# A change to a kernel

A Trainium2 kernel in raw Bass. Each change is traced through the code before it is run; then its result is given, and at the end why.

## The inputs

From the reference program:

~~~python
kernel_name = 'mk_recurrent_d1_jaxref_r2_e43003'
_drawn_inputs = setup_inputs
def setup_inputs(seed: int=0):
    np.random.seed(seed)
    _w = jnp.asarray
    def _L0_attn_setup():
        import jax, jax.numpy as jnp
        import numpy as np
        B, C, L = (64, 256, 2048)
        key = jax.random.key(seed)
        x = jax.random.normal(key, (B, C, L), dtype=jnp.float32)
        return {'x': x}
    _L0_attn_in = _L0_attn_setup()
    def _L0_ffn_setup():
        import jax, jax.numpy as jnp
        import numpy as np
        def sparsemax(z):
            E = z.shape[-1]
            z_sorted = -jnp.sort(-z, axis=-1)
            z_cum = jnp.cumsum(z_sorted, axis=-1)
            k = jnp.arange(1, E + 1, dtype=z.dtype)
            support = 1.0 + k * z_sorted > z_cum
            k_z = jnp.sum(support, axis=-1, keepdims=True)
            tau_sum = jnp.take_along_axis(z_cum, k_z.astype(jnp.int32) - 1, axis=-1)
            tau = (tau_sum - 1.0) / k_z.astype(z.dtype)
            return jnp.maximum(z - tau, 0.0)
        key = jax.random.key(seed)
        ks = jax.random.split(key, 6)
        B, S, D_IN, D_OUT, E, R = (8, 1024, 2048, 2048, 8, 16)
        x = jax.random.normal(ks[0], (B, S, D_IN), dtype=jnp.float32)
        W_base = jax.random.normal(ks[1], (D_OUT, D_IN), dtype=jnp.float32) * D_IN ** (-0.5)
        b_base = jax.random.normal(ks[2], (D_OUT,), dtype=jnp.float32) * 0.01
        W_router = jax.random.normal(ks[3], (E, D_IN), dtype=jnp.float32) * D_IN ** (-0.5)
        b_router = jnp.zeros((E,), dtype=jnp.float32)
        lora_A = jax.random.normal(ks[4], (E, D_IN, R), dtype=jnp.float32) * D_IN ** (-0.5)
        lora_B = jnp.zeros((E, R, D_OUT), dtype=jnp.float32)
        return {'x': x, 'W_base': W_base, 'b_base': b_base, 'W_router': W_router, 'b_router': b_router, 'lora_A': lora_A, 'lora_B': lora_B}
    _L0_ffn_in = _L0_ffn_setup()
    _d = {'L0_attn_x': _L0_attn_in['x'], 'L0_ffn_W_base': _L0_ffn_in['W_base'], 'L0_ffn_b_base': _L0_ffn_in['b_base'], 'L0_ffn_W_router': _L0_ffn_in['W_router'], 'L0_ffn_b_router': _L0_ffn_in['b_router'], 'L0_ffn_lora_A': _L0_ffn_in['lora_A'], 'L0_ffn_lora_B': _L0_ffn_in['lora_B']}
    _x0 = _d['L0_attn_x']
    _d['L0_attn_x'] = jax.random.normal(jax.random.fold_in(jax.random.key(seed), 1), (2, 2048, 2048), dtype=_x0.dtype)
    del _x0
    return _d
def setup_inputs(seed=0):
    import zlib
    import numpy as np
    out = dict(_drawn_inputs(seed))
    spreads = {'L0_ffn_b_router': (0.0, 0.658), 'L0_ffn_lora_B': (0.0, 0.1)}
    factors = {'L0_ffn_b_base': 8.0}
    for name, (base, spread) in spreads.items():
        noise = np.random.default_rng([zlib.crc32(name.encode()), seed]).standard_normal(out[name].shape)
        drawn = base * np.exp(spread * noise) if base else spread * noise
        out[name] = jnp.asarray(drawn.astype(out[name].dtype))
    for name, factor in factors.items():
        out[name] = (out[name] * factor).astype(out[name].dtype)
    return out
~~~

## The kernel

This version passes the check below. Parts that the changes do not touch are left out, as marked.

~~~python
def build(nc, x, W, b_base, Wr, b_router, lora_A, lora_B, out, g_dram):
    from contextlib import ExitStack
    import concourse.bass as bass
    from concourse import mybir
    F32, F16, BF16, U32 = mybir.dt.float32, mybir.dt.float16, mybir.dt.bfloat16, mybir.dt.uint32
    ALU = mybir.AluOpType
    ACT = mybir.ActivationFunctionType
    AX = mybir.AxisListType
    ds = bass.ds
    P = 128
    _, C, L = x.shape
    O = W.shape[0]
    E, _, R = lora_A.shape
    ER = E * R
    KB = L // P
    CH = 512
    NQ = L // CH
    BPQ = CH // P
    HALF = KB // 2
    PAIRS = C // P
    AUG = ER + E
    XS = 2.0 ** 8
    EPS = 1e-5
    AHEAD = 1
    EXP = 1 << 23
    B_PAIRS = 8
    B_STATS = PAIRS // B_PAIRS
    D_STEPS = B_PAIRS
    D_PAIRS = (PAIRS - B_PAIRS) // D_STEPS
    B_TILES = 2 * B_PAIRS
    WT = O // P
    IT_A, IT_R, IT_AT, IT_W = 0, 1, 2, 3
    ITEMS = IT_W + WT
    G_X0 = 0
    G_A = G_X0 + 4
    G_X1 = G_A + 4
    G_AT = G_X1 + 4
    G_W = G_AT + 4
    G_X2 = G_W + 4 * WT
    TB = G_X2 - 4 * 2
    HB = TB - 4
    PX = 8
    xr = x.rearrange("b c l -> (b c) l")
    outr = out.rearrange("b c l -> (b c) l")
    with ExitStack() as ctx:
        def sb(name, shape, dt):
            return ctx.enter_context(nc.sbuf_tensor(name, shape, dt))
        def sem(name):
            return ctx.enter_context(nc.semaphore(name))
# ... lines 50 to 60 left out
        xc = sb("xc", [P, 2, CH], F32)
# ... lines 62 to 67 left out
        pair_tab = sb("pair_tab", [P, 2, 2, 2], F32)
        bn = sb("bn", [P, 2, NQ, 6], F32)
        mv = sb("mv", [P, 2, 2], F32)
        vare = sb("vare", [P, 2], F32)
# ... lines 72 to 102 left out
        xo = [work[:, (2 + k) * CH:(3 + k) * CH] for k in range(2)]
        na = [work[:, (4 + k) * CH:(5 + k) * CH] for k in range(2)]
        gx = [work[:, (6 + k) * CH:(7 + k) * CH] for k in range(2)]
        ones = sb("ones", [P, P], F32)
        zb = [ctx.enter_context(nc.psum_tensor(f"zb{k}", [P, CH], F32)) for k in range(4)]
        tp = [ctx.enter_context(nc.psum_tensor(f"tp{k}", [P, CH], F32)) for k in range(2)]
        hb = ctx.enter_context(nc.psum_tensor("hb", [P, CH], F32))
        hwb = ctx.enter_context(nc.psum_tensor("hwb", [P, CH], F32))
        dsum = hwb[:, P:P + 2 * KB]
        s_const = sem("s_const")
        s_bias = sem("s_bias")
        s_ident = sem("s_ident")
        s_x0 = sem("s_x0")
        s_item = [sem(f"s_item{k}") for k in range(4)]
        s_ag = sem("s_ag")
        s_l1 = sem("s_l1")
        s_scaled = sem("s_scaled")
        s_at = sem("s_at")
        s_diag = sem("s_diag")
        s_zused = sem("s_zused")
        s_rt = sem("s_rt")
        s_rhi = sem("s_rhi")
        s_row = sem("s_row")
        s_rowu = sem("s_rowu")
        s_var = sem("s_var")
        s_std = sem("s_std")
        s_rstd = sem("s_rstd")
        s_xc = [sem(f"s_xc{k}") for k in range(2)]
        s_xn = sem("s_xn")
        s_tp = sem("s_tp")
        s_hi = sem("s_hi")
        s_lo = sem("s_lo")
        s_h = sem("s_h")
        s_hw = sem("s_hw")
        s_hwtp = sem("s_hwtp")
        s_hwT = sem("s_hwT")
        s_z = sem("s_z")
        s_zb = sem("s_zb")
        s_g = sem("s_g")
        s_gst = [sem(f"s_gst{k}") for k in range(2)]
        s_xp = sem("s_xp")
        s_xnp = sem("s_xnp")
        s_acc0 = sem("s_acc0")
        s_acc = sem("s_acc")
        s_dsum = sem("s_dsum")
        s_d = sem("s_d")
        s_e = sem("s_e")
        s_fin = sem("s_fin")
        s_fl = [sem(f"s_fl{k}") for k in range(2)]
        s_nrm = sem("s_nrm")
        s_out = [sem(f"s_out{k}") for k in range(2)]
        TILES_D = 2 * D_PAIRS
        early = [("early", n, q) for n in range(2) for q in range(NQ)]
        units, per_tile = [], {}
        for t in range(TILES_D):
            share = [early.pop(0) for _ in range(2 * NQ // TILES_D)]
            per_tile[t] = []
            for group in (share[0:2], share[2:3], [("tile", t, 0)], [("tile", t, 1)], share[3:] + [("tile", t, 2)],
                          [("tile", t, 3)]):
                per_tile[t].append(range(len(units), len(units) + len(group)))
                units += group
        assert not early and len(units) == TILES_D * NQ + 2 * NQ
        UNITS = len(units)
        load_count, total = [], [0, 0]
        for k, u in enumerate(units):
            total[k % 2] += 48 if u[0] == "early" else 32
            load_count.append(total[k % 2])
        fin0 = 2
        def tile_of(i, t):
            return B_TILES + TILES_D * i + t, B_PAIRS + D_PAIRS * i + t // 2, t % 2
        def next_of(j, n):
            return (j, 1) if n == 0 else (j + 1, 0)
        def rows(n, j):
            return ds(j * P + n * C, P)
        def cols(q):
            return slice(q * CH, (q + 1) * CH)
        def unit_place(i, u):
            kind, t, q = u
            if kind == "early":
                return t, i, q, None
            T, j, n = tile_of(i, t)
            return n, j, q, T
        block = ctx.enter_context(nc.Block())
        @block.sync
        def _(sp):
            for n in range(2):
                sp.dma_start(raw0[n], xr[rows(n, 0), :]).then_inc(s_x0, 16)
            sp.dma_start(stage[IT_A].rearrange("p (e v) -> p e v", e=E),
                         lora_A.rearrange("e (p k) r -> p e (k r)", p=P)).then_inc(s_item[IT_A], 16)
            sp.dma_start(stage[IT_R][0:E, :], Wr).then_inc(s_item[IT_R], 16)
            def load_chunk(T, j, n, q, group=None):
                if group is not None:
                    sp.wait_ge(s_tp, group + 1)
                sp.dma_start(xc[:, q % 2, :], xr[rows(n, j), cols(q)]).then_inc(s_xc[q % 2], 16)
            def load_w(m):
                k = (IT_W + m) % 4
                sp.dma_start(stage[k], W[m * P:(m + 1) * P, :]).then_inc(s_item[k], 16)
            load_w(0)
            sp.wait_ge(s_ag, 1)
            load_w(1)
            sp.wait_ge(s_rt, 1)
            load_w(2)
            sp.dma_start(b_lora[:, :], lora_B.rearrange("e r o -> (e r) o")).then_inc(s_const, 16)
            sp.dma_start(bias_r[:, :], b_router.rearrange("(a e) -> a e", a=1).to_broadcast([P, E]))\
                .then_inc(s_const, 16)
            for m in range(3, WT):
                sp.wait_ge(s_tp, G_AT + 4 * (m - 2))
                load_w(m)
                if m == 4:
                    sp.dma_start(bias[:, :], b_base.rearrange("(a o) -> a o", a=1).to_broadcast([P, O]))\
                        .then_inc(s_bias, 16)
                    for q in range(2):
                        load_chunk(2, 1, 0, q)
            def load_pair(p, order):
                sp.wait_ge(s_acc, AHEAD + order)
                for n in range(2):
                    sp.dma_start(xp[n], xr[rows(n, p), :]).then_inc(s_xp, 16)
            for n in range(2):
                sp.wait_ge(s_tp, G_X2 - 4 * (2 - n))
                sp.dma_start(xp[n], xr[rows(n, 1), :]).then_inc(s_xp, 16)
            load_chunk(2, 1, 0, 2, G_X2)
            load_chunk(2, 1, 0, 3, G_X2 + 1)
            def load_next(T, i, n, qs):
                nj, nn = next_of(i, n)
                for q in qs:
                    load_chunk(T + 1, nj, nn, q, TB + 4 * (T + 1) + q - 2)
            def early_pair(i, first=False):
                for n in range(2):
                    T = 2 * i + n
                    if first and n == 0:
                        load_next(T, i, n, (0, 1))
                        load_pair(0, 1)
                        load_next(T, i, n, (2, 3))
                        load_pair(2, 2)
                    else:
                        load_pair(B_STATS * i + n, B_STATS * i + n)
                        load_next(T, i, n, range(NQ))
            early_pair(1, first=True)
            with sp.Fori(2, B_PAIRS) as i:
                early_pair(i)
            for k in range(2):
                sp.wait_ge(s_gst[k], AHEAD + 16 * B_TILES * 2)
            def load_unit(i, k, ahead=0):
                n, j, q, _ = unit_place(i, units[k])
                b = k % 2
                down = ahead * P
                sp.dma_start(xa[b], xr[down:, :][rows(n, j), cols(q)]).then_inc(s_fl[b], 16)
                sp.dma_start(xo[b], xr[down:, :][rows(1 - n, j), cols(q)]).then_inc(s_fl[b], 16)
                if units[k][0] == "early":
                    sp.dma_start(gx[b], g_dram[down:, :][ds(j * P + n * B_PAIRS * P, P), cols(q)])\
                        .then_inc(s_fl[b], 16)
            def store_unit(i, k, last):
                n, j, q, _ = unit_place(i, units[k])
                sp.wait_ge(s_fin, fin0 + UNITS * i + k + 1)
                sp.dma_start(outr[rows(n, j), cols(q)], na[k % 2]).then_inc(s_out[k % 2], 16)
                if k + 2 < UNITS:
                    load_unit(i, k + 2)
                elif not last:
                    load_unit(i, k + 2 - UNITS, 1)
            sp.wait_ge(s_fin, fin0)
            load_unit(0, 0)
            load_unit(0, 1)
            def final_step(i, last=False):
                for t in range(TILES_D):
                    T, j, n = tile_of(i, t)
                    nj, nn = next_of(j, n)
                    e0, e1, f0, f1, f2, f3 = per_tile[t]
                    def load_next(q):
                        if last and t == TILES_D - 1:
                            return
                        sp.wait_ge(s_tp, TB + PX + 4 * (T + 1) + q - 1)
                        sp.dma_start(xc[:, q % 2, :], xr[rows(nn, nj), cols(q)]).then_inc(s_xc[q % 2], 16)
                    load_next(2)
                    for k in e0:
                        store_unit(i, k, last)
                    load_next(3)
                    for k in e1:
                        store_unit(i, k, last)
                    for group in (f0, f1, f2, f3):
                        for k in group:
                            store_unit(i, k, last)
            with sp.Fori(0, D_STEPS - 1) as i:
                final_step(i)
            final_step(D_STEPS - 1, last=True)
            for k in range(2):
                sp.wait_ge(s_out[k], AHEAD + 16 * D_STEPS * UNITS // 2)
        @block.gpsimd
        def _(pool):
            nc.gpsimd.memset(ident[:, :], 0.0).then_inc(s_ident, 1)
            nc.gpsimd.memset(ones[:, :], 1.0).then_inc(s_ident, 1)
            nc.gpsimd.memset(one8[:, :], 1.0).then_inc(s_ident, 1)
            for e in range(E):
                nc.gpsimd.memset(kio[:, e:e + 1], float(e + 1)).then_inc(s_ident, 1)
            for s in (s_hw, s_hwT, s_hwtp, s_z, s_acc, *s_gst, *s_out):
                nc.gpsimd.nop().then_inc(s, AHEAD)
            for tab in (mean, rs):
# ... lines 299 to 302 left out
            for n in range(2):
                pool.wait_ge(s_tp, G_X2 - 4 * n)
                nc.gpsimd.memset(acc[n], 0.0).then_inc(s_acc0, 1)
        IDENT = 6 + E
        def item_dst(w, a, m, q):
            if m >= IT_W:
                return w[:, 4 * q:4 * q + 4, (m - IT_W) * P:(m - IT_W + 1) * P]
            return a[:, 4 * q:4 * q + 4, 0:ER]
        def item_group(m):
            return G_AT if m == IT_AT else G_W + 4 * (m - IT_W)
        def x_group(T):
            return (G_X0, G_X1, G_X2)[T]
        @block.scalar
        def _(act):
            def row_sums(m, halves=(0, 1)):
                np_ = E if m == IT_R else P
                if 0 in halves:
                    if m == IT_AT:
                        act.wait_ge(s_at, 1)
                    else:
                        act.wait_ge(s_item[m % 4], 16 * (m // 4 + (m % 4 != IT_AT)))
                for h in halves:
                    part = slice(h * HALF, (h + 1) * HALF)
                    if m == IT_AT:
                        spare = a_lo[:, part, 0:ER]
                    else:
                        at = (m - IT_W if m >= IT_W else WT - 1) * P
                        spare = w_lo[0:np_, part, at:at + P]
                    nc.scalar.activation(spare, stage[m % 4][0:np_, :].rearrange("p (k c) -> p k c", k=KB)[:, part, :],
                                         ACT.Abs, accum_out=l1[0:np_, h, m:m + 1]).then_inc(s_l1, 1)
            def root():
                nc.scalar.activation(std[:, :], vare[:, :], ACT.Sqrt).then_inc(s_std, 1)
            def evacuate(dst, bank, group):
                act.wait_ge(s_tp, group + 1)
                nc.scalar.activation(dst, tp[bank][:, :].rearrange("p (k r) -> p k r", k=4), ACT.Copy)\
                    .then_inc(s_hi, 1)
            def item_hi(m):
                for q in range(4):
                    evacuate(item_dst(w_hi, a_hi, m, q), q % 2, item_group(m) + q)
                    if q % 2 == 1 and m + 2 < ITEMS:
                        row_sums(m + 2, (q // 2,))
            def hi_part(n, q, group):
                evacuate(xt_hi[:, n, 4 * q:4 * q + 4, :], q % 2, group)
            def hwT_out(T, n):
                act.wait_ge(s_hwtp, AHEAD + T + 1)
                nc.scalar.activation(hwT[:, n, :], hwb[0:ER, 0:P], ACT.Copy).then_inc(s_hwT, 1)
            def silu(count, b):
                act.wait_ge(s_zb, count + 1)
                nc.scalar.activation(zs[:, b, :], zs[:, b, :], ACT.Silu).then_inc(s_g, 1)
            def store_g(count, b, n, j, q):
                act.wait_ge(s_g, count + 1)
                act.dma_start(g_dram[ds(j * P + n * B_PAIRS * P, P), cols(q)], zs[:, b, :]).then_inc(s_gst[b], 16)
            act.wait_ge(s_var, 1)
            root()
            row_sums(IT_R)
            act.wait_ge(s_rt, 1)
            nc.scalar.activation(a_hi[:, :, ER:AUG], hb[:, 0:P].rearrange("p (k e) -> p k e", e=E), ACT.Copy)\
                .then_inc(s_rhi, 1)
            for q in range(4):
                hi_part(0, q, G_X0 + q)
            row_sums(IT_W)
            for q in range(4):
                hi_part(1, q, G_X1 + q)
            row_sums(IT_AT)
            item_hi(IT_AT)
            for m in range(IT_W, ITEMS):
                item_hi(m)
                c, place = divmod(m - IT_W - 4, 4)
                if c == 0 and place < 2:
                    hwT_out(place, place)
                if c >= 1 and place < 2:
                    silu(2 * (c - 1) + place, place)
                    store_g(2 * (c - 1) + place, place, place, 0, c - 1)
            def pair_root(p):
                act.wait_ge(s_var, p + 1)
                root()
            def pair_norm(order, scale=r2, offset=std):
                for n in range(2):
                    nc.scalar.activation(xp[n], xp[n], ACT.Identity, scale=scale[:, n:n + 1],
                                         bias=offset[:, n:n + 1]).then_inc(s_xnp, 1)
            pair_root(1)
            for n in range(2):
                silu(4 + n, n)
                store_g(4 + n, n, n, 0, 2)
            act.wait_ge(s_rstd, 2)
            pair_norm(0)
            act.wait_ge(s_z, AHEAD + 7)
            for q in range(4):
                hi_part(0, q, G_X2 + q)
            for n in range(2):
                silu(6 + n, n)
                store_g(6 + n, n, n, 0, 3)
            def early_tile(i, n, first=False, last=False):
                T = 2 * i + n
                p = B_STATS * i + n
                def hi(q):
                    hi_part(1 - n, q, TB + 4 * (T + 1) + q)
                def norm_stats():
                    pair_root(p)
                    act.wait_ge(s_rstd, p + 1)
                    pair_norm(p)
                if first:
                    act.wait_ge(s_z, AHEAD + 4 * T)
                    hi(0)
                    act.wait_ge(s_xp, 64)
                    pair_norm(1, rstd[:, :, 0], nmr[:, :, 0])
                else:
                    norm_stats()
                    act.wait_ge(s_z, AHEAD + 4 * T)
                    hi(0)
                hi(1)
                hwT_out(T, n)
                if last:
                    act.wait_ge(s_d, 1)
                    nc.scalar.activation(ex[:, :], ex[:, :], ACT.Exp).then_inc(s_e, 1)
                hi(2)
                if last:
                    load_ahead(i + 1, n, 0)
                silu(4 * T, 0)
                silu(4 * T + 1, 1)
                store_g(4 * T, 0, n, i, 0)
                store_g(4 * T + 1, 1, n, i, 1)
                hi(3)
                if last:
                    load_ahead(i + 1, n, 1)
                silu(4 * T + 2, 0)
                store_g(4 * T + 2, 0, n, i, 2)
                if first:
                    norm_stats()
                silu(4 * T + 3, 1)
                store_g(4 * T + 3, 1, n, i, 3)
            def load_ahead(j, n, q):
                act.dma_start(xc[:, q, :], xr[rows(n, j), cols(q)]).then_inc(s_xc[q], 16)
            early_tile(1, 0, first=True)
            early_tile(1, 1)
            with act.Fori(2, B_PAIRS - 1) as i:
                for n in range(2):
                    early_tile(i, n)
            early_tile(B_PAIRS - 1, 0)
            early_tile(B_PAIRS - 1, 1, last=True)
            def norm_unit(i, k):
                n, j, q, _ = unit_place(i, units[k])
                b = k % 2
                act.wait_ge(s_fl[b], total[b] * i + load_count[k])
                act.wait_ge(s_out[b], AHEAD + 16 * (UNITS // 2 * i + k // 2))
                f = pair_tab[:, 0 if units[k][0] == "early" else 1]
                nc.scalar.activation(na[b], xa[b], ACT.Identity, scale=f[:, 0, n:n + 1], bias=f[:, 1, n:n + 1])
                nc.scalar.activation(xo[b], xo[b], ACT.Identity, scale=f[:, 0, 1 - n:2 - n],
                                     bias=f[:, 1, 1 - n:2 - n]).then_inc(s_nrm, 1)
            def pair_columns(slot, j):
                act.drain()
                nc.scalar.copy(pair_tab[:, slot, 0, :], rstd[:, :, ds(j, 1)].rearrange("p n a -> p (n a)"))
                nc.scalar.copy(pair_tab[:, slot, 1, :], nmr[:, :, ds(j, 1)].rearrange("p n a -> p (n a)"))
                act.drain()
            def final_step(i, last=False):
                pair_columns(0, i)
                for t in range(TILES_D):
                    T, j, n = tile_of(i, t)
                    if n == 0:
                        pair_columns(1, j)
                    e0, e1, f0, f1, f2, f3 = per_tile[t]
                    def norms(group):
                        for k in group:
                            norm_unit(i, k)
                    def hi(q):
                        if last and t == TILES_D - 1:
                            return
                        hi_part(1 - n, q, TB + PX + 4 * (T + 1) + q)
                        if q >= 2 and not (last and t >= TILES_D - 2):
                            load_ahead(j + 1, n, q - 2)
                    norms(e0)
                    act.wait_ge(s_z, AHEAD + 4 * T)
                    hi(0)
                    norms(e1)
                    hi(1)
                    hwT_out(T, n)
                    norms(f0)
                    silu(4 * T, 0)
                    silu(4 * T + 1, 1)
                    hi(2)
                    norms(f1)
                    hi(3)
                    silu(4 * T + 2, 0)
                    norms(f2)
                    silu(4 * T + 3, 1)
                    norms(f3)
            with act.Fori(0, D_STEPS - 1) as i:
                final_step(i)
            final_step(D_STEPS - 1, last=True)
        @block.vector
        def _(dve):
            v = nc.vector
            def row_stats(src):
                for n in range(2):
                    for q in range(NQ):
                        v.bn_stats(bn[:, n, q, :], src[n][:, cols(q)])
                dve.drain()
                for n in range(2):
                    v.bn_aggr(mv[:, n, :], bn[:, n, :, :])
                dve.drain()
                v.tensor_scalar(vare[:, :], mv[:, :, 1], EPS, None, ALU.add).then_inc(s_var, 1)
            def row_tables(j, count):
                dve.wait_ge(s_std, count)
                v.reciprocal(r2[:, :], std[:, :])
                dve.drain()
                v.scalar_tensor_tensor(out=std[:, :], in0=mv[:, :, 0], scalar=-1.0, in1=r2[:, :],
                                       op0=ALU.mult, op1=ALU.mult)
                v.tensor_copy(mean[:, :, ds(j, 1)].rearrange("p n a -> p (n a)"), mv[:, :, 0])
                v.tensor_scalar(rs[:, :, ds(j, 1)].rearrange("p n a -> p (n a)"), r2[:, :], XS, None, ALU.mult)
                v.tensor_copy(rstd[:, :, ds(j, 1)].rearrange("p n a -> p (n a)"), r2[:, :])
                dve.drain()
                v.tensor_copy(nmr[:, :, ds(j, 1)].rearrange("p n a -> p (n a)"), std[:, :]).then_inc(s_rstd, 1)
            def scale_of(m):
                np_ = E if m == IT_R else P
                one = slice(m, m + 1)
                dve.wait_ge(s_l1, 2 * {IT_R: 1, IT_W: 2, IT_AT: 3}.get(m, m))
                v.tensor_scalar(l1[0:np_, 0, one], l1[0:np_, 0, one], l1[0:np_, 1, one], 2.0 ** -100, ALU.add, ALU.max)
                dve.drain()
                v.tensor_scalar(eb[0:np_, one], l1[0:np_, 0, one].bitcast(U32), 0xFF * EXP, None, ALU.bitwise_and)
                dve.drain()
                v.tensor_scalar(sc[0:np_, one], eb[0:np_, one], -1.0, float((2 * 127 + 14) * EXP), ALU.mult, ALU.add)
                v.tensor_scalar(us[0:np_, one], eb[0:np_, one], float(-(14 + 8) * EXP), None, ALU.add)
                dve.drain()
                v.tensor_scalar(isc[0:np_, one], sc[0:np_, one].bitcast(F32), XS, None, ALU.mult)
            def scale_half(m, h):
                np_ = E if m == IT_R else P
                half = stage[m % 4][0:np_, h * L // 2:(h + 1) * L // 2]
                v.tensor_scalar(half, half, sc[0:np_, m:m + 1].bitcast(F32), None, ALU.mult).then_inc(s_scaled, 1)
            def scale_item(m):
                scale_of(m)
                scale_half(m, 0)
                scale_half(m, 1)
            def norm_raw(n, q):
                v.tensor_scalar(xc[:, q % 2, :], raw0[n][:, cols(q)], mean[:, n, 0:1], rs[:, n, 0:1],
                                ALU.subtract, ALU.mult).then_inc(s_xn, 1)
            def norm_chunk(T, j, n, q):
                dve.wait_ge(s_xc[q % 2], 16 * (2 * (T - 2) + q // 2 + 1))
                v.tensor_scalar(xc[:, q % 2, :], xc[:, q % 2, :], mean[:, n, ds(j, 1)], rs[:, n, ds(j, 1)],
                                ALU.subtract, ALU.mult).then_inc(s_xn, 1)
            def split(dst, hi, bank, count):
                dve.wait_ge(s_hi, count)
                v.tensor_tensor(dst, tp[bank][:, :].rearrange("p (k r) -> p k r", k=4), hi, ALU.subtract)\
                    .then_inc(s_lo, 1)
            def lo_part(n, q, count):
                split(xt_lo[:, n, 4 * q:4 * q + 4, :], xt_hi[:, n, 4 * q:4 * q + 4, :], q % 2, count)
            def item_lo(m, between):
                for q in range(4):
                    split(item_dst(w_lo, a_lo, m, q), item_dst(w_hi, a_hi, m, q), q % 2, item_group(m) + q + 1 - 4)
                    if q < 3 and m + 1 < ITEMS:
                        scale_of(m + 1) if q == 0 else scale_half(m + 1, q - 1)
                    for slot, work_, *args in between:
                        if slot == q:
                            work_(*args)
            def build_diag(slot, columns):
                for a, (col, np_) in enumerate(columns):
                    v.tensor_scalar(slot[0:np_, a * P:a * P + np_], ident[0:np_, 0:np_], col, None, ALU.mult)
                dve.drain()
                v.memset(sp_n[:, :], 0.0).then_inc(s_diag, 1)
            def build_rows(c):
                if c:
                    dve.wait_ge(s_row, 2 * c + 1)
                for k, table in enumerate((us[:, :].bitcast(F32), isc[:, :])):
                    build_diag(diag[k], [(table[:, IT_W + 4 * c + a:IT_W + 4 * c + a + 1], P) for a in range(4)])
            def read_rows(c):
                dve.wait_ge(s_row, 2 * c + 2)
                v.tensor_copy(unscale[:, cols(c)], hwb[:, :]).then_inc(s_rowu, 1)
                dve.wait_ge(s_row, 2 * c + 3)
                v.tensor_tensor(b_lora[:, cols(c)], b_lora[:, cols(c)], hb[:, :], ALU.mult).then_inc(s_rowu, 1)
# ... lines 571 to 608 left out
            def mix_h(T):
                dve.wait_ge(s_h, T + 1)
                dve.wait_ge(s_hwtp, AHEAD + T)
                v.tensor_tensor(haug[:, :], hb[:, 0:AUG], unscale_aug[:, :], ALU.mult)
                dve.drain()
                v.tensor_tensor(sp_z[:, :], haug[:, ER:AUG], bias_r[:, :], ALU.add)
                dve.drain()
                v.max(sp_s[:, :], sp_z[:, :])
                dve.drain()
                v.tensor_tensor_scan(sp_c[:, :], one8[:, :], sp_s[:, :], 0.0, ALU.mult, ALU.add)
                v.tensor_tensor(sp_k[:, :], sp_s[:, :], kio[:, :], ALU.mult)
                dve.drain()
                v.scalar_tensor_tensor(out=sp_u[:, :], in0=sp_k[:, :], scalar=1.0, in1=sp_c[:, :],
                                       op0=ALU.add, op1=ALU.is_gt, accum_out=sp_n[:, 0:1])
                dve.drain()
                v.scalar_tensor_tensor(out=sp_v[:, :], in0=sp_s[:, :], scalar=1.0, in1=sp_u[:, :],
                                       op0=ALU.mult, op1=ALU.mult, accum_out=sp_n[:, 1:2])
                v.reciprocal(sp_n[:, 2:3], sp_n[:, 0:1])
                dve.drain()
                v.tensor_scalar(sp_n[:, 3:4], sp_n[:, 1:2], -1.0, sp_n[:, 2:3], ALU.add, ALU.mult)
                dve.drain()
                v.tensor_scalar(sp_w[:, :], sp_z[:, :], sp_n[:, 3:4], 0.0, ALU.subtract, ALU.max)
                dve.drain()
                v.tensor_tensor(hw[:, :].rearrange("p (e r) -> p e r", e=E),
                                haug[:, 0:ER].rearrange("p (e r) -> p e r", e=E),
                                sp_w[:, :].rearrange("p (e a) -> p e a", a=1).to_broadcast([P, E, R]),
                                ALU.mult).then_inc(s_hw, 1)
            def z_out(chunks):
                for count, bank, q, b in chunks:
                    dve.wait_ge(s_z, AHEAD + count + 1)
                    v.tensor_tensor(zs[:, b, :], zb[bank][:, :], unscale[:, cols(q)], ALU.mult).then_inc(s_zused, 1)
                dve.drain()
                for count, bank, q, b in chunks:
                    v.tensor_tensor(zs[:, b, :], zs[:, b, :], bias[:, cols(q)], ALU.add).then_inc(s_zb, 1)
            def first_z_out(c, n):
                if c == 0 and n == 0:
                    dve.wait_ge(s_bias, 16)
                if c:
                    dve.wait_ge(s_gst[n], AHEAD + 16 * c)
                z_out([(2 * c + n, 2 * (c % 2) + n, c, n)])
            def g_stored(T, q):
                dve.wait_ge(s_gst[q % 2], AHEAD + 16 * (2 * T + q // 2))
            dve.wait_ge(s_const, 32)
            for m in range(IT_W, ITEMS):
                c, place = divmod(m - IT_W - 4, 4)
                between = []
                if c == 0 and place < 2:
                    between.append((1, mix_h, place))
                if c >= 1 and place < 2:
                    between.append((1, first_z_out, c - 1, place))
                if place == 2:
                    between.append((3, build_rows, c + 1))
                if place == 3:
                    between.append((3, read_rows, c + 1))
                item_lo(m, between)
            def pair_stats(p, order):
                dve.wait_ge(s_xp, 32 * order + 32)
                row_stats(xp)
                row_tables(p, p + 1)
            def pair_sums(order, half):
                part = slice(half * 1024, half * 1024 + 1024)
                if half == 0:
                    dve.wait_ge(s_xnp, 2 * order + 2)
                v.tensor_tensor(dtmp, xp[1][:, part], xp[0][:, part], ALU.subtract)
                dve.drain()
                v.tensor_tensor(xp[0][:, part], xp[0][:, part], dtmp, ALU.mult)
                v.tensor_tensor(xp[1][:, part], xp[1][:, part], dtmp, ALU.mult)
                dve.drain()
                v.tensor_tensor(acc[0][:, part], acc[0][:, part], xp[0][:, part], ALU.add)
                last = v.tensor_tensor(acc[1][:, part], acc[1][:, part], xp[1][:, part], ALU.subtract)
                if half == 1:
                    dve.drain()
                    v.memset(sp_v[:, :], 0.0).then_inc(s_acc, 1)
            pair_stats(1, 0)
            dve.drain()
            norm_chunk(2, 1, 0, 0)
            norm_chunk(2, 1, 0, 1)
            first_z_out(2, 0)
            first_z_out(2, 1)
            dve.wait_ge(s_acc0, 2)
            pair_sums(0, 0)
            lo_part(0, 0, HB + 4 * 2 + 1)
            norm_chunk(2, 1, 0, 2)
            lo_part(0, 1, HB + 4 * 2 + 2)
            norm_chunk(2, 1, 0, 3)
            pair_sums(0, 1)
            lo_part(0, 2, HB + 4 * 2 + 3)
            lo_part(0, 3, HB + 4 * 2 + 4)
            first_z_out(3, 0)
            first_z_out(3, 1)
            def exponents():
                dve.wait_ge(s_dsum, 1)
                v.tensor_scalar(dcol[:, :], dsum, float(C) ** -0.5, None, ALU.mult)
                dve.drain()
                v.tensor_scalar(ex[:, 0:2 * KB], dcol[:, :], 0.0, -1.0, ALU.max, ALU.mult)
                dve.drain()
                v.tensor_tensor(ex[:, 2 * KB:4 * KB], dcol[:, :], ex[:, 0:2 * KB], ALU.add).then_inc(s_d, 1)
            def p_columns():
                dve.wait_ge(s_e, 1)
                v.tensor_tensor(dcol[:, :], ex[:, 0:2 * KB], ex[:, 2 * KB:4 * KB], ALU.add)
                dve.drain()
                v.reciprocal(dcol[:, :], dcol[:, :])
                dve.drain()
                v.tensor_tensor(dcol[:, :], dcol[:, :], ex[:, 2 * KB:4 * KB], ALU.mult)
                dve.drain()
            def p_row(g):
                dve.wait_ge(s_tp, TB + 4 * (B_TILES + 1) + g + 1)
                v.tensor_copy(prow[g // NQ][:, cols(g % NQ)], tp[g % 2][:, :]).then_inc(s_lo, 1)
            def p_rows():
                for g in range(2 * NQ):
                    if g >= 2:
                        p_row(g - 2)
                    for a in range(BPQ):
                        v.tensor_scalar(diag[g % 2][:, a * P:(a + 1) * P], ident[:, :],
                                        dcol[:, BPQ * g + a:BPQ * g + a + 1], None, ALU.mult)
                    dve.drain()
                    v.memset(sp_n[:, :], 0.0).then_inc(s_diag, 1)
                p_row(2 * NQ - 2)
                p_row(2 * NQ - 1)
                dve.drain()
                v.memset(sp_n[:, :], 0.0).then_inc(s_fin, fin0)
                dve.drain()
            def early_tile(i, n, first=False, last=False):
                T = 2 * i + n
                nj, nn = next_of(i, n)
                p = B_STATS * i + n
                order = 1 if first else p
                def lo(q):
                    lo_part(nn, q, HB + 4 * (T + 1) + q + 1)
                mix_h(T)
                norm_chunk(T + 1, nj, nn, 0)
                norm_chunk(T + 1, nj, nn, 1)
                if not first:
                    pair_stats(p, p)
                    dve.drain()
                    pair_sums(order, 0)
                lo(0)
                norm_chunk(T + 1, nj, nn, 2)
                if first:
                    pair_sums(order, 0)
                pair_sums(order, 1)
                lo(1)
                norm_chunk(T + 1, nj, nn, 3)
                if last:
                    exponents()
                lo(2)
                if last:
                    p_columns()
                g_stored(T, 0)
                g_stored(T, 1)
                z_out([(4 * T, 0, 0, 0), (4 * T + 1, 1, 1, 1)])
                lo(3)
                if last:
                    p_rows()
                    for q in range(2):
                        norm_chunk(T + 2, i + 1, n, q)
                g_stored(T, 2)
                z_out([(4 * T + 2, 2, 2, 0)])
                if first:
                    pair_stats(p, p)
                    dve.drain()
                    pair_sums(p, 0)
                    pair_sums(p, 1)
                g_stored(T, 3)
                z_out([(4 * T + 3, 3, 3, 1)])
            early_tile(1, 0, first=True)
            early_tile(1, 1)
            with dve.Fori(2, B_PAIRS - 1) as i:
                for n in range(2):
                    early_tile(i, n)
            early_tile(B_PAIRS - 1, 0)
            early_tile(B_PAIRS - 1, 1, last=True)
            def finish(i, k):
                kind, _t, _q = units[k]
                n, j, q, T = unit_place(i, units[k])
                b = k % 2
                dve.wait_ge(s_nrm, UNITS * i + k + 1)
                v.tensor_tensor(xo[b], xo[b], na[b], ALU.subtract)
                dve.drain()
                v.tensor_tensor(xo[b], xo[b], prow[n][:, cols(q)], ALU.mult)
                dve.drain()
                v.scalar_tensor_tensor(out=na[b], in0=na[b], scalar=2.0, in1=xo[b], op0=ALU.mult, op1=ALU.add)
                dve.drain()
                if kind == "tile":
                    dve.wait_ge(s_g, 4 * T + q + 1)
                v.tensor_tensor(na[b], na[b], gx[b] if kind == "early" else zs[:, q % 2, :], ALU.mult)
                dve.drain()
                v.tensor_tensor(na[b], na[b], xa[b], ALU.add).then_inc(s_fin, 1)
            def final_step(i, last=False):
                for t in range(TILES_D):
                    T, j, n = tile_of(i, t)
                    nj, nn = next_of(j, n)
                    e0, e1, f0, f1, f2, f3 = per_tile[t]
                    def finishes(group):
                        for k in group:
                            finish(i, k)
                    def next_lo(q):
                        if last and t == TILES_D - 1:
                            return
                        lo_part(nn, q, HB + 4 * (T + 1) + q + 1)
                        if q < 2:
                            norm_chunk(T + 1, nj, nn, q + 2)
                    def norm_ahead(q):
                        if not (last and t >= TILES_D - 2):
                            norm_chunk(T + 2, j + 1, n, q)
                    mix_h(T)
                    finishes(e0)
                    next_lo(0)
                    finishes(e1)
                    next_lo(1)
                    z_out([(4 * T, 0, 0, 0), (4 * T + 1, 1, 1, 1)])
                    finishes(f0)
                    next_lo(2)
                    finishes(f1)
                    next_lo(3)
                    z_out([(4 * T + 2, 2, 2, 0)])
                    norm_ahead(0)
                    finishes(f2)
                    norm_ahead(1)
                    z_out([(4 * T + 3, 3, 3, 1)])
                    finishes(f3)
            with dve.Fori(0, D_STEPS - 1) as i:
                final_step(i)
            final_step(D_STEPS - 1, last=True)
        @block.tensor
        def _(pe):
            mm = nc.tensor.matmul
            def transpose_group(bank, src, group):
                if not isinstance(group, int) or group >= 2:
                    pe.wait_ge(s_lo, group - 1)
                for a in range(4):
                    last = nc.tensor.transpose(tp[bank][:, a * P:(a + 1) * P], src[:, a * P:(a + 1) * P], ident[:, :])
                last.then_inc(s_tp, 1)
            def transpose_chunk(T, q, group):
                pe.wait_ge(s_xn, 4 * T + q + 1)
                transpose_group(q % 2, xc[:, q % 2, :], group)
            def passes(n, k):
                return ((xt_hi[:, n, k, :], 0), (xt_hi[:, n, k, :], 1), (xt_lo[:, n, k, :], 0))
            def hidden(n):
                for k in range(KB):
                    for a, (lhs, w) in enumerate(passes(n, k)):
                        last = mm(hb[:, 0:AUG], lhs, (a_hi, a_lo)[w][:, k, :], start=(k == 0 and a == 0),
                                  stop=(k == KB - 1 and a == 2))
                last.then_inc(s_h, 1)
            def base(bank, n, c, ks):
                for k in ks:
                    for a, (lhs, w) in enumerate(passes(n, k)):
                        mm(zb[bank][:, :], lhs, (w_hi, w_lo)[w][:, k, cols(c)], start=(k == 0 and a == 0), stop=False)
            def lora(bank, n, c):
                mm(zb[bank][:, :], hwT[:, n, :], b_lora[:, cols(c)], start=False, stop=True).then_inc(s_z, 1)
            def transpose_hw(T):
                pe.wait_ge(s_hw, AHEAD + T + 1)
                pe.wait_ge(s_hwT, AHEAD + T)
                nc.tensor.transpose(hwb[0:ER, 0:P], hw[:, :], ident[:, :]).then_inc(s_hwtp, 1)
            def item_group_pe(m, q):
                if q == 0:
                    pe.wait_ge(s_scaled, 4 if m == IT_AT else 2 * (m - IT_W + 3))
                transpose_group(q % 2, stage[m % 4][:, 4 * q * P:4 * (q + 1) * P], item_group(m) + q)
            def make_rows(c):
                for k, bank in enumerate((hwb, hb)):
                    pe.wait_ge(s_diag, 2 + 2 * c + k)
                    mm(bank[:, :], ones[:, :], diag[k], start=True, stop=True).then_inc(s_row, 1)
# ... lines 871 to 895 left out
            hidden(0)
            for c in range(NQ - 1):
                banks = [2 * (c % 2) + n for n in range(2)]
                if c == 2:
# ... lines 900 to 913 left out
                for n in range(2):
                    lora(banks[n], n, c)
            pe.wait_ge(s_rowu, 2 + 2 * NQ)
            pe.wait_ge(s_zused, 4)
            base(2, 0, 3, range(KB))
            lora(2, 0, 3)
            for q in range(4):
                transpose_chunk(2, q, G_X2 + q)
                base(3, 1, 3, range(4 * q, 4 * q + 4))
            lora(3, 1, 3)
            def tile(T, n, px, sums=False, last=False):
                def next_chunk(q):
                    if not last:
                        transpose_chunk(T + 1, q, TB + px + 4 * (T + 1) + q)
                def bank_free(c):
                    pe.wait_ge(s_zused, 4 * T + c - 3)
                pe.wait_ge(s_lo, TB + px + 4 * T + 4)
                pe.wait_ge(s_hw, AHEAD + T)
                hidden(n)
# ... lines 933 to 956 left out
                for k in range(KB):
                    base(3, n, 3, [k])
                    if sums and k % 2 == 1:
                        g = k // 2
                        pe.wait_ge(s_diag, 1 + 2 * NQ + g + 1)
                        pe.wait_ge(s_lo, TB + 4 * (B_TILES + 1) + g - 1)
                        mm(tp[g % 2][:, :], ones[:, :], diag[g % 2], start=True, stop=True).then_inc(s_tp, 1)
                lora(3, n, 3)
            with pe.Fori(1, B_PAIRS - 1) as i:
                for n in range(2):
                    tile(2 * i + n, n, 0)
            tile(B_TILES - 2, 0, 0)
            tile(B_TILES - 1, 1, 0, sums=True)
            with pe.Fori(0, D_STEPS - 1) as i:
                for t in range(TILES_D):
                    T, _j, n = tile_of(i, t)
                    tile(T, n, PX)
            for t in range(TILES_D):
                T, _j, n = tile_of(D_STEPS - 1, t)
                tile(T, n, PX, last=(t == TILES_D - 1))
def kernel(L0_attn_x, L0_ffn_W_base, L0_ffn_b_base, L0_ffn_W_router, L0_ffn_b_router, L0_ffn_lora_A, L0_ffn_lora_B):
    import numpy as np
    import concourse.bacc as bacc
    from concourse import mybir
    from concourse.bass_utils import run_bass_kernel_spmd
# ... lines 982 to 987 left out
    args = [nc.dram_tensor(k, a.shape, mybir.dt.from_np(a.dtype), kind="ExternalInput").ap() for k, a in ins.items()]
    shape = ins["in_x"].shape
    out = nc.dram_tensor("out_0", shape, mybir.dt.float32, kind="ExternalOutput").ap()
    g_dram = nc.dram_tensor("g_early", (shape[1], shape[2]), mybir.dt.float32, kind="Internal").ap()
# ... lines 992 to 995 left out
~~~

## The check

Each version is built for the chip and then run in the instruction-level simulator with its race detector on. The run must end, and the outputs must be finite and agree with the reference within bounds. A version can fail by a data race, a semaphore race, a deadlock, NaN or inf, wrong values, a read of memory that it has not written, or a refusal by the build. The simulator fills memory that was never written with NaN and refuses most reads of bytes that still belong to an earlier tile.

## Change 1, to the kernel above

~~~diff
--- before.py
+++ after.py
@@ -157,7 +157,7 @@
         for t in range(TILES_D):
             share = [early.pop(0) for _ in range(2 * NQ // TILES_D)]
             per_tile[t] = []
-            for group in (share[0:2], share[2:3], [("tile", t, 0)], [("tile", t, 1)], share[3:] + [("tile", t, 2)],
+            for group in (share[0:2], share[2:4], [("tile", t, 0)], [("tile", t, 1)], share[4:] + [("tile", t, 2)],
                           [("tile", t, 3)]):
                 per_tile[t].append(range(len(units), len(units) + len(group)))
                 units += group
@@ -222,21 +222,26 @@
                 sp.dma_start(xp[n], xr[rows(n, 1), :]).then_inc(s_xp, 16)
             load_chunk(2, 1, 0, 2, G_X2)
             load_chunk(2, 1, 0, 3, G_X2 + 1)
-            def load_next(T, i, n, qs):
+            def load_rest(T, i, n):
                 nj, nn = next_of(i, n)
-                for q in qs:
+                for q in (2, 3):
                     load_chunk(T + 1, nj, nn, q, TB + 4 * (T + 1) + q - 2)
+            def load_ahead(T, j, n):
+                for q in range(2):
+                    load_chunk(T + 2, j, n, q, TB + 4 * (T + 1) + q + 2)
+            for q in range(2):
+                load_chunk(3, 1, 1, q, G_X2 + q + 2)
             def early_pair(i, first=False):
                 for n in range(2):
                     T = 2 * i + n
                     if first and n == 0:
-                        load_next(T, i, n, (0, 1))
                         load_pair(0, 1)
-                        load_next(T, i, n, (2, 3))
+                        load_rest(T, i, n)
                         load_pair(2, 2)
                     else:
                         load_pair(B_STATS * i + n, B_STATS * i + n)
-                        load_next(T, i, n, range(NQ))
+                        load_rest(T, i, n)
+                    load_ahead(T, i + 1, n)
             early_pair(1, first=True)
             with sp.Fori(2, B_PAIRS) as i:
                 early_pair(i)
@@ -381,11 +386,11 @@
                     nc.scalar.activation(xp[n], xp[n], ACT.Identity, scale=scale[:, n:n + 1],
                                          bias=offset[:, n:n + 1]).then_inc(s_xnp, 1)
             pair_root(1)
+            act.wait_ge(s_rstd, 2)
+            pair_norm(0)
             for n in range(2):
                 silu(4 + n, n)
                 store_g(4 + n, n, n, 0, 2)
-            act.wait_ge(s_rstd, 2)
-            pair_norm(0)
             act.wait_ge(s_z, AHEAD + 7)
             for q in range(4):
                 hi_part(0, q, G_X2 + q)
@@ -416,19 +421,15 @@
                     act.wait_ge(s_d, 1)
                     nc.scalar.activation(ex[:, :], ex[:, :], ACT.Exp).then_inc(s_e, 1)
                 hi(2)
-                if last:
-                    load_ahead(i + 1, n, 0)
                 silu(4 * T, 0)
                 silu(4 * T + 1, 1)
                 store_g(4 * T, 0, n, i, 0)
                 store_g(4 * T + 1, 1, n, i, 1)
                 hi(3)
-                if last:
-                    load_ahead(i + 1, n, 1)
+                if first:
+                    norm_stats()
                 silu(4 * T + 2, 0)
                 store_g(4 * T + 2, 0, n, i, 2)
-                if first:
-                    norm_stats()
                 silu(4 * T + 3, 1)
                 store_g(4 * T + 3, 1, n, i, 3)
             def load_ahead(j, n, q):
@@ -685,17 +686,19 @@
             norm_chunk(2, 1, 0, 1)
             first_z_out(2, 0)
             first_z_out(2, 1)
-            dve.wait_ge(s_acc0, 2)
-            pair_sums(0, 0)
             lo_part(0, 0, HB + 4 * 2 + 1)
             norm_chunk(2, 1, 0, 2)
             lo_part(0, 1, HB + 4 * 2 + 2)
             norm_chunk(2, 1, 0, 3)
-            pair_sums(0, 1)
             lo_part(0, 2, HB + 4 * 2 + 3)
             lo_part(0, 3, HB + 4 * 2 + 4)
             first_z_out(3, 0)
+            dve.wait_ge(s_acc0, 2)
+            pair_sums(0, 0)
+            norm_chunk(3, 1, 1, 0)
+            norm_chunk(3, 1, 1, 1)
             first_z_out(3, 1)
+            pair_sums(0, 1)
             def exponents():
                 dve.wait_ge(s_dsum, 1)
                 v.tensor_scalar(dcol[:, :], dsum, float(C) ** -0.5, None, ALU.mult)
@@ -736,8 +739,6 @@
                 def lo(q):
                     lo_part(nn, q, HB + 4 * (T + 1) + q + 1)
                 mix_h(T)
-                norm_chunk(T + 1, nj, nn, 0)
-                norm_chunk(T + 1, nj, nn, 1)
                 if not first:
                     pair_stats(p, p)
                     dve.drain()
@@ -760,13 +761,14 @@
                 lo(3)
                 if last:
                     p_rows()
-                    for q in range(2):
-                        norm_chunk(T + 2, i + 1, n, q)
-                g_stored(T, 2)
-                z_out([(4 * T + 2, 2, 2, 0)])
                 if first:
                     pair_stats(p, p)
                     dve.drain()
+                norm_chunk(T + 2, i + 1, n, 0)
+                g_stored(T, 2)
+                z_out([(4 * T + 2, 2, 2, 0)])
+                norm_chunk(T + 2, i + 1, n, 1)
+                if first:
                     pair_sums(p, 0)
                     pair_sums(p, 1)
                 g_stored(T, 3)
~~~

### Trace

1. Hunks in order.
- `per_tile` grouping: `share[2:4]` in the fourth-step group, `share[4:]` before tile chunk 2. Touches `units`, `load_count`, `xa`/`xo`/`na`/`gx`, `s_fl`, `s_fin`, `s_nrm`, `s_out`.
- Sync: `load_next` becomes `load_rest` (chunks 2, 3 of T+1) and `load_ahead` (chunks 0, 1 of T+2), plus a prologue load of T=3 chunks 0, 1. Touches `xc`, `s_xc`, `s_tp`.
- Scalar prologue: `pair_norm(0)` goes ahead of two silus. Touches `xp`, `s_xnp`, `s_rstd`.
- Scalar `early_tile`: the last tile's `load_ahead` calls go; the first tile's `norm_stats` moves ahead of silu 2.
- Vector prologue: `pair_sums(0, ...)` later; `norm_chunk(3, 1, 1, 0/1)` added.
- Vector `early_tile`: chunks 0, 1 of T+1 removed at the head; chunks 0, 1 of T+2 normalised near the tail; the first tile's `pair_stats` moves earlier.

2. Constants. C = 2048, so PAIRS = 16, B_PAIRS = 8, D_STEPS = 8, D_PAIRS = 1, TILES_D = 2, B_TILES = 16, B_STATS = 2. `early` holds 8 units, 4 per tile. The old groups have sizes 2,1,1,1,2,1; the new ones 2,2,1,1,1,1. Both give 8 per tile and UNITS = 16, so the assert holds; `share[4:]` is empty.

3. Is `load_count` still balanced? New order for t=0: E E E E T0 T1 T2 T3. Even slots: 48+48+32+32 = 160; odd slots the same. The old order gave E,E,T,T on each parity too. The totals come from the same list that the loads follow, so `total[b] * i + load_count[k]` matches.

4. Can the second unit in `e1` (k=3) starve? Vector `finish(i, 3)` waits `s_nrm` 16i+4; scalar `norm_unit(3)` waits for `s_fl[1]`, filled by the load inside `store_unit(1)`, which sits in `e0`, before `load_next(3)`. `store_unit(1)` waits for `s_fin` of unit 1, finished in `finishes(e0)`. Unit 4 (`f0`) is loaded in `store_unit(2)`, behind `load_next(3)`, whose wait is for chunk 1 of T+1 being transposed. That chunk was normalised by the previous tile's `norm_ahead(1)` and its bank needs only the previous tile's last `lo`. Nothing there waits on unit 4. For t=1, units 10 and 11 load at stores 8 and 9 in the same manner. Closed.

5. Are `zs` and `gx` reused safely under the new order? `f0` reads `zs[0]` and `f1` reads `zs[1]` before `z_out` of chunk 2 and chunk 3 overwrite them. `gx[b]` is reloaded by `load_unit(k+2)` only after `s_fin` of unit k, whose multiply has read it. Unit 6 triggers the load of early unit 8 into `gx[0]`, last read by unit 2. Safe.

6. Sync loads, values. TB = G_X2-8, so group TB+4*3 = G_X2+4 is T=3 chunk 0. The prologue `load_chunk(3, 1, 1, q, G_X2 + q + 2)` waits `s_tp` ≥ G_X2+q+3: T=2 chunk q+2, the previous occupant of `xc[q]`, has been transposed. `load_rest(2)` waits for G_X2+4+1 and +2: T=3 chunks 0, 1 transposed, then loads chunks 2, 3. `load_ahead(2, 2, 0)` waits for T=3 chunks 2, 3. A middle trip T=8 loads T=10 rows `(n=0, j=5)`; 10 = 2*5+0. The last, T=15, loads T=17 with rows `(1, 8)`, the rows the deleted scalar calls used, waiting for TB+64+q+3, T=16 chunk q+2. Each write of `xc` therefore follows its last reader.

7. `s_xc` counts: `norm_chunk` waits `16 * (2 * (T - 2) + q // 2 + 1)`. T=3 q=0 needs 48 on slot 0: T2 q0, T2 q2, T3 q0 give 48. One load per slot is in flight, since the next waits for a transpose that follows normalisation, which follows full arrival. The Trainium skill's DMA page warns that two DMAs in flight on one semaphore can fill each other's count; that cannot occur here. T=17's two loads are issued once only, because the scalar calls are gone; in the D phase scalar loads start with T=18.

8. `s_xn` order. Transposes wait `4 * T + q + 1`. Vector order becomes T2 q0..q3, T3 q0, q1 (prologue), T3 q2, q3, T4 q0, q1 in tile 2, and so on up to T17 q0, q1 in tile 15. Tile 16's `next_lo` adds T17 q2, q3. The sequence is unbroken.

9. Are the statistics ready for the earlier normalisation of pair i+1? Tile 2 normalises T=4, pair 2: `pair_stats(p, p)` with p=2 now precedes it, and `dve.drain()` stands between the table writes and the read. Tile 3 uses pair 2. Tiles 4, 5 use pair 3, computed in tile 3. Tiles 14, 15 use pair 8, computed in tile 8. Prologue T=3 uses pair 1, computed by `pair_stats(1, 0)`. All written first.

10. Does the first tile deadlock? Vector after `lo(3)` enters `pair_stats(2, 2)`, waiting `s_xp` 96. Sync issues `load_pair(2, 2)` after `load_rest(2)` and `s_acc` ≥ 3; orders 0 and 1 are summed before `lo(1)`. Vector raises `s_var` to 3; scalar, now right after `hi(3)`, runs `norm_stats`, raises `s_std`, waits `s_rstd` 3, and normalises. Vector then needs `s_gst` for chunks 0 and 1, whose stores scalar issued before `hi(3)`. Silu 2 waits for `s_zb`, given by vector's `z_out` after that. `pair_sums(2, ...)` waits `s_xnp` 6, already raised. Had scalar kept silu 2 ahead of `norm_stats`, the moved `pair_stats` would have met a cycle; the matching move removes it.

11. Does `load_ahead(T)` ahead of `load_pair(T+1)` close a cycle in the steady loop? `load_ahead` needs T+1 chunks 2, 3 transposed. Vector's `lo(2)` and `lo(3)`, which precede the new `norm_chunk(T+2, ...)`, already need these. Vector tile T needs pair T, loaded before `load_rest(T)`. `load_pair(T+1)` is needed only in tile T+1. Lines inside `tile` are partly left out (lines 933 to 956); the new vector waits add nothing beyond what `lo(3)` demanded, so their placement does not decide it. No cycle.

12. Prologue. Scalar's `pair_norm(0)` waits `s_rstd` 2, from `pair_stats(1, 0)`, which precedes `first_z_out(2, ...)`; silus follow. Vector's `lo_part` four times needs the transposes, and these need T2 chunks 2, 3, whose normalisations sit between the `lo` calls. `first_z_out(3, 0)` waits for the 7th z, computed before those transposes, and `s_gst[0]` ≥ 49, from stores of counts 0, 2, 4. `norm_chunk(3, ...)` needs only T2 chunks 2, 3 transposed. `load_pair(0, 1)` waits `s_acc` 2, raised after `pair_sums(0, 1)`, ahead of any use of pair 0. `s_acc0` is still waited before the first `acc` read. The aliasing of `dtmp` and `acc` is in left-out lines; the sums only move later and remain in phase B, where the same buffers are used each tile.

13. In the last tile `p_rows` still follows `lo(3)`; T=17 chunk 1 is normalised after `z_out` of chunk 2, and its first reader waits by `s_xn`. Names: sync's `final_step` defines its own `load_next`; scalar's `load_ahead` remains defined before `final_step`. Register expressions such as `i + 1` in `ds` occur already through `next_of`.

14. Weighing. No fault was found. The riskiest new access is the normalisation of T=4 in tile 2 with pair 2's tables, closed by the moved `pair_stats(p, p)` and its drain, with scalar's `norm_stats` moved to match. The early overwrite of `xc` is closed by the `s_tp` wait on group `TB + 4 * (T + 1) + q + 2`. The forecast is a pass.

Verdict before the run: it passes the check (chance of passing: 90 in 100).

### Result

The version passed the check.

## Why change 1 passed

A near version failed with a data race:

~~~text
RaceCondition: Single-core race (core 0)
WRITE(xc) without proper synchronization with prior op WRITE(xc) that updates s_xc0 to 496, but this WRITE only waited on s_xc0 >= 480. Both are SDMA packets (numbered per (queue, engine) ring, over the whole run, in the order their producers registered them): prior is packets on HWDGE queue of SP (qSPDynamicHW) engines 0,1,2,3,4,5,6,7,8,9,10,11,12,13,14,15 (#115 on engine 0); current is packets on HWDGE queue of SP (qSPDynamicHW) engines 0,1,2,3,4,5,6,7,8,9,10,11,12,13,14,15 (#119 on engine 0): same ring (engine 0), but no packet from #115 up to (not including) #119 carries DMB or WB, and a b [cut]
[cut]
~~~

From that version to this one:

~~~diff
--- before.py
+++ after.py
@@ -246,6 +246,4 @@
             with sp.Fori(2, B_PAIRS) as i:
                 early_pair(i)
-            with sp.Fori(2, B_PAIRS) as i:
-                early_pair(i)
             for k in range(2):
                 sp.wait_ge(s_gst[k], AHEAD + 16 * B_TILES * 2)
~~~

The place most easily broken is the reuse of the two `xc` slots by chunks loaded a tile earlier. `load_chunk` holds each load that is given a group with `sp.wait_ge(s_tp, group + 1)`. The transpose that raises `s_tp` waits on `s_xn`, and `norm_chunk` raises `s_xn` only after its `s_xc` wait. So a slot is rewritten only once its previous load has landed and been read. This needs every load to occur once, with the group of the slot's previous chunk.

The near version ran `with sp.Fori(2, B_PAIRS) as i:` twice. The first loop's last load of slot 0 is T=17 chunk 0, which raises `s_xc0` to 16 * 31 = 496. The second starts again at T=4: its `s_acc` and `s_tp` thresholds are already met, so `load_rest` rewrites slot 0 with T=5 chunk 2. One `xc` DMA (T=17 chunk 1, slot 1) and two `xp` DMAs separate the two writes, as #115 and #119 suggest. The proven 480 is T=16 chunk 2, the last occupant before.

Here the next load into slot 0 is in `final_step`, which waits for the transpose of T=17 chunk 0, and hence for 496.

The rule comes from the code and the message, and agrees with the Trainium skill: a DMA that touches bytes an earlier DMA writes needs that DMA's completion, because one queue does not order them.

On a chip. No chip run of this version is shown, and a pass in the simulator leaves that open.

The trace in hindsight. The forecast was right. Steps 6 and 7 decided it: each load waits for the transposition of the slot's previous chunk, so one load per slot is in flight.

Step 1 is false in "`share[2:4]` in the fourth-step group": it is the second group. Step 3 is false in "The old order gave E,E,T,T on each parity too": the old order was E E E T T E T T, so the odd slots ran E,T,E,T; the total of 160 stands.

Step 12 rested on left-out lines for `dtmp` and `acc`, and step 11 leaves lines of `tile` unread. The pass settles both doubts for the simulator only. Step 10's cycle, with silu 2 left ahead of `norm_stats`, is sound from the code but not run.

To carry over. When loads are moved a tile ahead in a two-slot buffer, check that every load waits for the reader of that slot's previous load. Check also that its loop runs once, since thresholds on a counter that only rises hold nothing back when the same trips are repeated.
